# Rescheduling of the late input-spectrum transforms among the convolution-kernel table products, on the tensor and scalar engines

A Trainium2 kernel in raw Bass, reviewed for correctness before it was run.

## The reference

~~~python
import numpy as np
import jax
import jax.numpy as jnp
def _softmax(x, axis=-1):
    return jax.nn.softmax(x, axis=axis)
def _gelu(x):
    return jax.nn.gelu(x, approximate=True)
def _silu(x):
    return jax.nn.silu(x)
def _sigmoid(x):
    return jax.nn.sigmoid(x)
def _layernorm(x, axis=-1, eps=1e-05):
    m = jnp.mean(x, axis=axis, keepdims=True)
    v = jnp.var(x, axis=axis, keepdims=True)
    return (x - m) / jnp.sqrt(v + eps)
def _scatter_add(tgt, idx, src, axis=0):
    return tgt.at[idx].add(src)
def _segment_sum(src, seg, n):
    return jax.ops.segment_sum(src, seg, n)
kernel_name = 'mk_prb_d2_jaxref_r8_fef1eb'
def setup_inputs(seed: int=0):
    np.random.seed(seed)
    _w = jnp.asarray
    def _L0_attn_setup():
        import jax, jax.numpy as jnp
        import numpy as np
        B, L, H, N = (4, 512, 128, 64)
        LN_EPS = 1e-05
        def _s4d_kernel(log_A_real, A_imag, C_re, C_im, log_dt, length):
            A = -jnp.exp(log_A_real) + 1j * A_imag
            dt = jnp.exp(log_dt)[:, None]
            dtA = dt * A
            C = C_re + 1j * C_im
            Ct = C * (jnp.exp(dtA) - 1.0) / A
            l = jnp.arange(length, dtype=jnp.float32)
            V = jnp.exp(dtA[:, :, None] * l[None, None, :])
            K = 2.0 * jnp.real(jnp.einsum('hn,hnl->hl', Ct, V))
            return K
        key = jax.random.key(seed)
        ks = jax.random.split(key, 6)
        x = jax.random.normal(ks[0], (B, L, H), dtype=jnp.float32)
        log_A_real = jnp.log(0.5 * jnp.ones((H, N), dtype=jnp.float32))
        A_imag = jnp.broadcast_to(jnp.pi * jnp.arange(N, dtype=jnp.float32), (H, N))
        C_re = jax.random.normal(ks[1], (H, N), dtype=jnp.float32) * 0.5
        C_im = jax.random.normal(ks[2], (H, N), dtype=jnp.float32) * 0.5
        u = jax.random.uniform(ks[3], (H,), dtype=jnp.float32)
        log_dt = u * (jnp.log(0.1) - jnp.log(0.001)) + jnp.log(0.001)
        D = jax.random.normal(ks[4], (H,), dtype=jnp.float32)
        ln_w = jnp.ones((H,), dtype=jnp.float32)
        ln_b = jnp.zeros((H,), dtype=jnp.float32)
        return {'x': x, 'log_A_real': log_A_real, 'A_imag': A_imag, 'C_re': C_re, 'C_im': C_im, 'log_dt': log_dt, 'D': D, 'ln_w': ln_w, 'ln_b': ln_b}
    _L0_attn_in = _L0_attn_setup()
    def _L0_ffn_setup():
        import jax, jax.numpy as jnp
        import numpy as np
        EMB_DIM = 128
        HIDDEN = int(2 / 3 * 4 * EMB_DIM)
        NUM_EXPERTS = 8
        TOP_K = 2
        B, S = (4, 128)
        key = jax.random.key(seed)
        ks = jax.random.split(key, 5)
        sc = 1.0 / np.sqrt(EMB_DIM)
        sh = 1.0 / np.sqrt(HIDDEN)
        return {'x': jax.random.normal(ks[0], (B, S, EMB_DIM), dtype=jnp.float32), 'Wg': jax.random.normal(ks[1], (NUM_EXPERTS, EMB_DIM), dtype=jnp.float32) * sc, 'W1': jax.random.normal(ks[2], (NUM_EXPERTS, HIDDEN, EMB_DIM), dtype=jnp.float32) * sc, 'W2': jax.random.normal(ks[3], (NUM_EXPERTS, HIDDEN, EMB_DIM), dtype=jnp.float32) * sc, 'W3': jax.random.normal(ks[4], (NUM_EXPERTS, EMB_DIM, HIDDEN), dtype=jnp.float32) * sh}
    _L0_ffn_in = _L0_ffn_setup()
    def _L1_attn_setup():
        import jax, jax.numpy as jnp
        import numpy as np
        OUT_DIM = 128
        key = jax.random.key(seed)
        k1, k2, k3, k4 = jax.random.split(key, 4)
        B, N, D = (4, 256, 128)
        s = 1.0 / np.sqrt(D)
        return {'x': jax.random.normal(k1, (B, N, D), dtype=jnp.float32), 'W_query': jax.random.normal(k2, (D, OUT_DIM), dtype=jnp.float32) * s, 'W_key': jax.random.normal(k3, (D, OUT_DIM), dtype=jnp.float32) * s, 'W_value': jax.random.normal(k4, (D, OUT_DIM), dtype=jnp.float32) * s}
    _L1_attn_in = _L1_attn_setup()
    def _L1_ffn_setup():
        import jax, jax.numpy as jnp
        import numpy as np
        MAX_THRESHOLD = 0.125
        key = jax.random.key(seed)
        ks = jax.random.split(key, 5)
        B, S, D, FF, E = (2, 256, 128, 512, 8)
        sd = 1.0 / np.sqrt(D)
        sf = 1.0 / np.sqrt(FF)
        return {'inputs': jax.random.normal(ks[0], (B, S, D), dtype=jnp.float32), 'Wg': jax.random.normal(ks[1], (D, E), dtype=jnp.float32) * sd, 'bg': jnp.zeros((E,), dtype=jnp.float32), 'Wt': jax.random.normal(ks[2], (D, 1), dtype=jnp.float32) * sd, 'bt': jnp.zeros((1,), dtype=jnp.float32), 'W1': jax.random.normal(ks[3], (E, D, FF), dtype=jnp.float32) * sd, 'b1': jnp.zeros((E, FF), dtype=jnp.float32), 'W2': jax.random.normal(ks[4], (E, FF, D), dtype=jnp.float32) * sf, 'b2': jnp.zeros((E, D), dtype=jnp.float32)}
    _L1_ffn_in = _L1_ffn_setup()
    _d = {'L0_attn_x': _L0_attn_in['x'], 'L0_attn_log_A_real': _L0_attn_in['log_A_real'], 'L0_attn_A_imag': _L0_attn_in['A_imag'], 'L0_attn_C_re': _L0_attn_in['C_re'], 'L0_attn_C_im': _L0_attn_in['C_im'], 'L0_attn_log_dt': _L0_attn_in['log_dt'], 'L0_attn_D': _L0_attn_in['D'], 'L0_attn_ln_w': _L0_attn_in['ln_w'], 'L0_attn_ln_b': _L0_attn_in['ln_b'], 'L0_ffn_Wg': _L0_ffn_in['Wg'], 'L0_ffn_W1': _L0_ffn_in['W1'], 'L0_ffn_W2': _L0_ffn_in['W2'], 'L0_ffn_W3': _L0_ffn_in['W3'], 'L1_attn_W_query': _L1_attn_in['W_query'], 'L1_attn_W_key': _L1_attn_in['W_key'], 'L1_attn_W_value': _L1_attn_in['W_value'], 'L1_ffn_Wg': _L1_ffn_in['Wg'], 'L1_ffn_bg': _L1_ffn_in['bg'], 'L1_ffn_Wt': _L1_ffn_in['Wt'], 'L1_ffn_bt': _L1_ffn_in['bt'], 'L1_ffn_W1': _L1_ffn_in['W1'], 'L1_ffn_b1': _L1_ffn_in['b1'], 'L1_ffn_W2': _L1_ffn_in['W2'], 'L1_ffn_b2': _L1_ffn_in['b2']}
    _x0 = _d['L0_attn_x']
    _d['L0_attn_x'] = jax.random.normal(jax.random.fold_in(jax.random.key(seed), 1), (4, 1024, 128), dtype=_x0.dtype)
    del _x0
    return _d
def reference(L0_attn_x, L0_attn_log_A_real, L0_attn_A_imag, L0_attn_C_re, L0_attn_C_im, L0_attn_log_dt, L0_attn_D, L0_attn_ln_w, L0_attn_ln_b, L0_ffn_Wg, L0_ffn_W1, L0_ffn_W2, L0_ffn_W3, L1_attn_W_query, L1_attn_W_key, L1_attn_W_value, L1_ffn_Wg, L1_ffn_bg, L1_ffn_Wt, L1_ffn_bt, L1_ffn_W1, L1_ffn_b1, L1_ffn_W2, L1_ffn_b2):
    def _L0_attn_ref(x, log_A_real, A_imag, C_re, C_im, log_dt, D, ln_w, ln_b):
        import jax, jax.numpy as jnp
        import numpy as np
        B, L, H, N = (4, 512, 128, 64)
        LN_EPS = 1e-05
        def _s4d_kernel(log_A_real, A_imag, C_re, C_im, log_dt, length):
            A = -jnp.exp(log_A_real) + 1j * A_imag
            dt = jnp.exp(log_dt)[:, None]
            dtA = dt * A
            C = C_re + 1j * C_im
            Ct = C * (jnp.exp(dtA) - 1.0) / A
            l = jnp.arange(length, dtype=jnp.float32)
            V = jnp.exp(dtA[:, :, None] * l[None, None, :])
            K = 2.0 * jnp.real(jnp.einsum('hn,hnl->hl', Ct, V))
            return K
        b, length, h = x.shape
        K = _s4d_kernel(log_A_real, A_imag, C_re, C_im, log_dt, length)
        n = 2 * length
        Xf = jnp.fft.rfft(x, n=n, axis=1)
        Kf = jnp.fft.rfft(K, n=n, axis=1)
        y = jnp.fft.irfft(Xf * Kf.T[None, :, :], n=n, axis=1)[:, :length, :]
        z = y + x * D[None, None, :]
        r = x + z
        mu = jnp.mean(r, axis=-1, keepdims=True)
        var = jnp.var(r, axis=-1, keepdims=True)
        out = (r - mu) * jax.lax.rsqrt(var + LN_EPS) * ln_w + ln_b
        return out
    def _L0_ffn_ref(x, Wg, W1, W2, W3):
        import jax, jax.numpy as jnp
        import numpy as np
        EMB_DIM = 128
        HIDDEN = int(2 / 3 * 4 * EMB_DIM)
        NUM_EXPERTS = 8
        TOP_K = 2
        B, S = (4, 128)
        gate_logits = jnp.einsum('bsd,ed->bse', x, Wg)
        top_v, top_i = jax.lax.top_k(gate_logits, TOP_K)
        mask = jnp.any(top_i[..., :, None] == jnp.arange(NUM_EXPERTS), axis=-2)
        sparse_logits = jnp.where(mask, gate_logits, -jnp.inf)
        gating = jax.nn.softmax(sparse_logits, axis=-1)
        h1 = jnp.einsum('bsd,ehd->bseh', x, W1)
        h2 = jnp.einsum('bsd,ehd->bseh', x, W2)
        hidden = jax.nn.silu(h1) * h2
        expert_out = jnp.einsum('bseh,edh->bsed', hidden, W3)
        return jnp.einsum('bsed,bse->bsd', expert_out, gating)
    def _L1_attn_ref(x, W_query, W_key, W_value):
        import jax, jax.numpy as jnp
        import numpy as np
        OUT_DIM = 128
        q = jnp.einsum('bnd,de->bne', x, W_query)
        k = jnp.einsum('bnd,de->bne', x, W_key)
        v = jnp.einsum('bnd,de->bne', x, W_value)
        sqrt_d = jnp.sqrt(jnp.asarray(OUT_DIM, dtype=jnp.float32))
        scores = jnp.einsum('bie,bje->bij', q, k) / sqrt_d
        attn = jax.nn.softmax(scores, axis=1)
        return jnp.einsum('bij,bie->bje', attn, v)
    def _L1_ffn_ref(inputs, Wg, bg, Wt, bt, W1, b1, W2, b2):
        import jax, jax.numpy as jnp
        import numpy as np
        MAX_THRESHOLD = 0.125
        x = inputs.reshape(-1, inputs.shape[-1])
        gate = jax.nn.softmax(x @ Wg + bg, axis=-1)
        thr = jax.nn.sigmoid(x @ Wt + bt) * MAX_THRESHOLD
        adapted = gate - thr
        mask = (adapted >= 0).astype(x.dtype)
        w = adapted * mask
        s = jnp.sum(w, axis=-1, keepdims=True)
        s = jnp.where(s == 0, jnp.ones_like(s), s)
        w = w / s
        h = jax.nn.gelu(jnp.einsum('td,edf->etf', x, W1) + b1[:, None, :])
        eo = jnp.einsum('etf,efd->etd', h, W2) + b2[:, None, :]
        out = jnp.einsum('te,etd->td', w, eo)
        return out.reshape(inputs.shape)
    x = L0_attn_x
    xn = _layernorm(x, axis=-1)
    x = x + _L0_attn_ref(xn, L0_attn_log_A_real, L0_attn_A_imag, L0_attn_C_re, L0_attn_C_im, L0_attn_log_dt, L0_attn_D, L0_attn_ln_w, L0_attn_ln_b) + _L0_ffn_ref(xn, L0_ffn_Wg, L0_ffn_W1, L0_ffn_W2, L0_ffn_W3)
    xn = _layernorm(x, axis=-1)
    x = x + _L1_attn_ref(xn, L1_attn_W_query, L1_attn_W_key, L1_attn_W_value) + _L1_ffn_ref(xn, L1_ffn_Wg, L1_ffn_bg, L1_ffn_Wt, L1_ffn_bt, L1_ffn_W1, L1_ffn_b1, L1_ffn_W2, L1_ffn_b2)
    return x
_drawn_inputs = setup_inputs
def setup_inputs(seed=0):
    import zlib
    import numpy as np
    out = dict(_drawn_inputs(seed))
    spreads = {'L0_attn_log_A_real': (-0.6931471824645996, 0.6),
     'L0_attn_ln_w': (1.0, 0.2),
     'L0_attn_ln_b': (0.0, 0.1),
     'L1_ffn_bg': (0.0, 0.365),
     'L1_ffn_b1': (0.0, 0.372),
     'L1_ffn_b2': (0.0, 0.1)}
    factors = {}
    for name, (base, spread) in spreads.items():
        noise = np.random.default_rng([zlib.crc32(name.encode()), seed]).standard_normal(out[name].shape)
        drawn = base * np.exp(spread * noise) if base else spread * noise
        out[name] = jnp.asarray(drawn.astype(out[name].dtype))
    for name, factor in factors.items():
        out[name] = (out[name] * factor).astype(out[name].dtype)
    return out
~~~

## The kernel before

This version passed the check below.

Parts that the change does not touch are left out, as marked.

~~~python
import math
from contextlib import ExitStack
import numpy as np
import concourse.bass as bass
from concourse import mybir
F32 = mybir.dt.float32
F32R = mybir.dt.float32r
ALU = mybir.AluOpType
ACT = mybir.ActivationFunctionType
AX = mybir.AxisListType
B, L, H = 4, 1024, 128
N = 64
P = 128
G = L // P
W = B * P
E = 8
HID0 = 341
J0 = -(-HID0 // P)
HID1 = 512
J1 = HID1 // P
LN_EPS = 1e-5
THRESHOLD = 0.125
T = G * B
NC = (2 * B * L - E) // W + E
HALF0 = J0 * P
WA, WD = 2 * HALF0, J0 * P
MIN_PAIRS, MAX_PAIRS = (2 * B * L // W - 2) // 2, (NC - 3) // 2
SURE_CHUNKS = 3 + 2 * MIN_PAIRS
assert NC % 2 == 1
GW = 10
UN1 = E * J1
STAGES = 3
STEPS = 20
PAIR = 2 * STEPS + 8
STATIC_PAIRS = MIN_PAIRS - 2
TURNS = 1 + 2 * STATIC_PAIRS + 4
PER_CHUNK, EARLY = 6, 12
SM = 8
BLOCKS = 4
POSITION_BANK = (0, 1, 2, 3, 4, 5, 7, 3)
BATCHES = ((0, 1), (1, 2), (2, 4), (4, 6), (6, G))
MAGIC_ROOT = 1597463007.0
RW = P + 1
SCALE = float(1.0 / np.sqrt(np.float32(H)))
LO = 32
NB = 10
HH = H // 2
CH = 16
HC = HH // 2
LEAD = G - 1
KC = HH // CH
HG = 4
C = 512
CT = C // P
M = C // P
HM = M // 2
HF = C // 2
MAGIC = 1.5 * 2.0 ** 23
MAGIC_13 = 1.5 * 2.0 ** 10
TWO_PI = 6.283185
INV_2PI = 1.0 / (2.0 * math.pi)
INV_2PI_HI = float(np.round(INV_2PI * 2 ** 14) / 2 ** 14)
INV_2PI_LO = INV_2PI - INV_2PI_HI
LN2_HI = 355.0 / 512.0
LN2_LO = math.log(2.0) - LN2_HI
class Tally:
    def __init__(self, sem):
        self.sem, self.n = sem, 0
    def mark(self, instruction):
        instruction.then_inc(self.sem, 1)
        self.n += 1
        return self.n
def program(nc, x, state_params, log_dt, skip, ln_w, wg0, w0, lag_row, prefix,
            dft_fwd, dft_inv, wqk_t, wv, wg1, gate_bias, w1_1, b1, w2_1, b2, out):
    ctx = ExitStack()
    with ctx:
        def sb(name, shape, dt=F32):
            return ctx.enter_context(nc.sbuf_tensor(name, shape, dt))
        def sem(name):
            return ctx.enter_context(nc.semaphore(name))
        gates_dram = nc.dram_tensor("gates_dram", (T, E, P), F32).ap()
        x_slots = nc.dram_tensor("x_slots", (NC * W, H), F32).ap()
        y_slots = nc.dram_tensor("y_slots", (NC * W, H), F32).ap()
        w0_split = nc.dram_tensor("w0_split", (E, P, J0, 2, 2 * P), F32).ap()
        WCOLS = 2 * E * HID1
        ws_hi = sb("ws_hi", [P, P], F32R)
        ws_lo = sb("ws_lo", [P, P], F32R)
        wv_sb = sb("wv_sb", [P, P])
        wg1_parts = sb("wg1_parts", [P, 2, GW], F32R)
        xn = sb("xn", [P, T, RW])
        acc = sb("acc", [P, G, W])
        gate2 = sb("gate2", [P, T])
        slot = sb("slot", [P, 2, T], mybir.dt.int32)
        pairs = sb("pairs", [P, 1], mybir.dt.int32)
        first_blocks = sb("first_blocks", [P, 1], mybir.dt.int32)
        expert_of = sb("expert_of", [P, NC], mybir.dt.int32)
        ident = sb("ident", [P, P])
        stats = sb("stats", [P, 2 * B, 6])
        eps = sb("eps", [P, 2])
        bias1 = sb("bias1", [P, GW])
        vec_rows = sb("vec_rows", [P, 2, P])
        b1_sb = sb("b1_sb", [P, E * J1])
        b2_sb = sb("b2_sb", [P, E])
        mid1 = sb("mid1", [P, 3, T])
        mid1_mv = sb("mid1_mv", [P, T, 2])
        phase = ExitStack()
        def tmp(name, shape, dt=F32):
            return phase.enter_context(nc.sbuf_tensor(name, shape, dt))
        mv = tmp("mv", [P, G * B, 2])
        rstd = tmp("rstd", [P, G * B])
        shift0 = tmp("shift0", [P, G * B])
        newton = tmp("newton", [P, G * B])
        consts = tmp("consts", [P, LO + NB + E + E * E])
        count_up = consts[:, 0:LO]
        base_lags = consts[:, LO:LO + NB]
        rev = consts[:, LO + NB:LO + NB + E]
        upto = consts[:, LO + NB + E:].rearrange("p (e f) -> p e f", e=E)
        wg0_sb = tmp("wg0_sb", [P, E])
        small = tmp("small", [P, 4, HH])
        ks = tmp("ks", [P, 24, HH])
        exp2 = tmp("exp2", [P, 2 * HH], mybir.dt.int32)
        th_hi = tmp("th_hi", [P, HH], F32R)
        route = tmp("route", [P, 4, E])
        slot_f = tmp("slot_f", [P, 2, T])
        expert_f = tmp("expert_f", [P, NC])
        base = tmp("base", [P, 7, NB, HH])
        low = tmp("low", [P, 2, HH, LO])
# ... lines 128 to 182 left out
        gs = tmp("gs", [P, 2, G * B])
        gates_turned = tmp("gates_turned", [P, len(BATCHES), P])
        gate_row1 = tmp("gate_row1", [P, 4, W])
        part1 = tmp("part1", [P, 2, W])
# ... lines 187 to 214 left out
        ps = ctx.enter_context(nc.psum_tensor("ps", [P, 8, W], F32))
# ... lines 216 to 228 left out
        ranked = sem("ranked")
        slots_done = sem("slots_done")
        block_in = [sem(f"block_in{i}") for i in range(BLOCKS)]
        blocks_done = sem("blocks_done")
# ... lines 233 to 247 left out
        k_mm_done = sem("k_mm_done")
        k_copied = sem("k_copied")
        place_done = sem("place_done")
        w0_hi_done = sem("w0_hi_done")
# ... lines 252 to 344 left out
        def all_chunks(engine, body):
            body(0, 0, 0, 3, 0)
            for i in range(STATIC_PAIRS):
                body(2 * i + 1, i, 1, 3, 2 * i + 1)
                body(2 * i + 2, i + 1, 0, 3, 2 * i + 2)
            engine.wait_ge(slots_done, 3)
            n = engine.value_load(pairs[0:1, 0:1], min_val=1, max_val=MAX_PAIRS - MIN_PAIRS + 1)
            q, k = 2 * STATIC_PAIRS + 1, STATIC_PAIRS
# ... lines 353 to 359 left out
        def spectrum(n):
            return n // 8, n // 4 % 2, n // 2 % 2, n % 2
        turn_bank = lambda g: 7 if g in (1, 2, 4, 6) else 6
        is_first = lambda q: isinstance(q, int) and q == 0
        down_bank = lambda g, e: 6 if is_first(g) and e == 2 else 4 + e % 2
        is_at = lambda g, u, g_, u_: isinstance(g, int) and (g, u) == (g_, u_)
        k_bank = lambda c: 6 - 2 * (c % 2)
# ... lines 367 to 374 left out
        def uv_after(n):
            m = 4 * (n // G + 1) + n % G // 2
            return m if n % 2 == 1 and m < 4 * B else None
        def u_before(k):
            b, i = uv_piece(k + 5)
            return 4 * b + min(i, 1) + 1 if b < B else None
        def u_dst(m, u):
            b, i = uv_piece(m)
# ... lines 383 to 394 left out
        def _(sp):
# ... lines 396 to 443 left out
            for s in range(2):
                sp.wait_ge(w0_stored[s], 16 * E // 2)
            sp.wait_ge(slots_done, 3)
            for q in range(2):
                e = expert(q)
# ... lines 449 to 501 left out
            y_store(final_chunk, 0)
            for n in range(TURNS, len(pieces1)):
                piece_load(n)
            sp.wait_ge(y_stored[1], half * 16)
# ... lines 506 to 539 left out
        def _(pool):
# ... lines 541 to 556 left out
            pool.wait_ge(blanks_out, 16 * (-(-NC // 2) + 1))
            pool.wait_ge(slots_done, 3)
            pool.wait_ge(xn_ready, G)
            BT = T // BLOCKS
# ... lines 561 to 570 left out
            for b in range(B):
                for k in range(2):
                    gather(gate_row1[:, k, b * P:(b + 1) * P], b, k, first_y_in)
            pool.wait_ge(w1_lo_done, len(pieces1))
            for g in range(1, G):
                if g == 2:
                    pool.wait_ge(hid1_lo_done, 4)
                if g >= 3:
                    pool.wait_ge(hid1_lo_done, 16 * (g - 2) - 2)
                    pool.wait_ge(both_added, g - 2)
                for k in range(2):
                    for b in range(B):
                        gather(rows_y[:, g % 2, k, b], g * B + b, k, rows_y_in[g % 2])
        @block.scalar
        def _(act_e):
            copy = lambda dst, src: nc.scalar.activation(dst, src, ACT.Copy)
            def root0(half):
                t = slice(half * T // 2, (half + 1) * T // 2)
                act_e.wait_ge(stats_done, half + 1)
                nc.scalar.activation(rstd[:, t], mv[:, t, 1], ACT.Sqrt, bias=eps[:, 0:1]).then_inc(root_done, 1)
            def normalise0(g):
                act_e.wait_ge(scale0_ready, g // 4 + 1)
                for t in range(g * B, (g + 1) * B):
                    last = nc.scalar.activation(xn[:, t, 0:P], xn[:, t, 0:P], ACT.Identity, bias=shift0[:, t:t + 1],
                                                scale=rstd[:, t:t + 1])
                last.then_inc(xn_ready, 1)
            def xt_copy(g):
                act_e.wait_ge(xt_done, g + 1)
                copy(xt[:, g % 2], ps[:, g % 2]).then_inc(xt_copied, 1)
            def spectrum_copy(n):
                c, m, part_, odd = spectrum(n)
                act_e.wait_ge(spectra_mm, n + 1)
                copy(z[:, m + HM * odd, c, part_], ps[:, n % 4]).then_inc(spectra_copied, 1)
            xt_copy(0)
            xt_copy(1)
            act_e.wait_ge(qk_mm, 1)
            copy(ws_hi[:], ps[:, 4, 0:P]).then_inc(ws_hi_done, 1)
            root0(0)
            for g in range(2, 4):
                xt_copy(g)
            for g in range(4):
                normalise0(g)
                xt_copy(g + 4)
            root0(1)
            act_e.wait_ge(decay_done, 1)
            nc.scalar.activation(ks[:, 5], ks[:, 4], ACT.Tanh, scale=0.5).then_inc(trig_done, 1)
            nc.scalar.activation(ks[:, 6], ks[:, 4], ACT.Exp).then_inc(trig_done, 1)
            act_e.wait_ge(phase_done, 1)
            nc.scalar.activation(ks[:, 7], ks[:, 12], ACT.Sin, scale=TWO_PI).then_inc(trig_done, 1)
            nc.scalar.activation(ks[:, 8], ks[:, 12], ACT.Sin, scale=TWO_PI / 2).then_inc(trig_done, 1)
            for g in range(4, 6):
                normalise0(g)
            for n in range(2):
                spectrum_copy(n)
            act_e.wait_ge(counted, 1)
            copy(counts[:], ps[:, 6, 0:2 * P].rearrange("p (a t) -> p a t", a=2)).then_inc(counts_copied, 1)
            for g in range(6, G):
                normalise0(g)
            act_e.wait_ge(top2_done, 1)
            nc.scalar.activation(p2, m2, ACT.Exp).then_inc(top2_exp_done, 1)
            for n in range(2, 6):
                spectrum_copy(n)
            act_e.wait_ge(ws_in, 32)
            copy(wg1_parts[:, 0], wsmall[:]).then_inc(ws_hi_done, 1)
            def w0_high(e):
                act_e.wait_ge(wraw_in[e % 2], 16 * (e // 2 + 1))
                if e >= 2:
                    act_e.wait_ge(w0_stored[e % 2], 16 * (e // 2))
                copy(wc[:, e % 2, :, 0], wraw[:, e % 2].rearrange("p (j w) -> p j w", j=J0)).then_inc(w0_hi_done, 1)
            def k_copy(c):
                for half in range(2):
                    g = (half * KC + c) * CH // HG
                    act_e.wait_ge(k_mm_done, 2 * c + half + 1)
                    copy(k_out[:, g:g + CH // HG], ps[:, k_bank(c) + half].rearrange("p (i w) -> p i w", w=P)).then_inc(k_copied, 1)
            for e in range(2):
                w0_high(e)
            act_e.wait_ge(decay_done, 2)
            nc.scalar.activation(base[:, 3], base[:, 3], ACT.Exp).then_inc(base_done, 1)
            act_e.wait_ge(phase_done, 2)
            nc.scalar.activation(base[:, 4], base[:, 0], ACT.Sin, scale=TWO_PI).then_inc(base_done, 1)
            nc.scalar.activation(base[:, 5], base[:, 0], ACT.Sin, scale=TWO_PI / 2).then_inc(base_done, 1)
            act_e.wait_ge(base_done, 3)
            nc.scalar.activation(base[:, 5], base[:, 5], ACT.Square).then_inc(base_done, 1)
            for n in range(6, 16 - KC // 2):
                if n == 8:
                    w0_high(2)
                spectrum_copy(n)
            w0_high(3)
            act_e.wait_ge(blanks_out, 16 * (-(-NC // 2) + 1))
            for c in range(KC):
                if 1 <= c <= KC // 2:
                    spectrum_copy(15 - KC // 2 + c)
                k_copy(c)
                if c < 2:
                    for e in range(2 * c + 4, 2 * c + 6):
                        w0_high(e)
            for i in range(2):
                act_e.wait_ge(k_t_done, i + 1)
                copy(k_t.rearrange("p t (g a) -> p a g t", a=HG)[:, 2 * i:2 * i + 2],
                     ps[:, 2 * i:2 * i + 2, 0:2 * P].rearrange("p a (g t) -> p a g t", t=G)).then_inc(k_t_copied, 1)
            for n in range(4):
                m, odd = divmod(n, 2)
                act_e.wait_ge(khat_mm, n + 1)
                copy(khat[:, m + HM * odd].rearrange("p (c r) h -> p r c h", c=2),
                     ps[:, 4 + n].rearrange("p (r c h) -> p r c h", r=2, c=2)).then_inc(khat_copied, 1)
            def input_high(q, s):
                act_e.wait_ge(xct_done, q + 1)
                copy(xct_hi[:, s], ps[:, 6]).then_inc(xct_hi_done, 1)
            def gate_half(q, s, j):
                f, r = width0(j), (s + j) % 2
                act_e.wait_ge(up_done, q * J0 + j + 1)
                nc.scalar.activation(act[0:f, r], ps[0:f, r], ACT.Silu).then_inc(act_done, 1)
            def output(q, k, s):
                act_e.wait_ge(chunk_done, q + 1)
                if not is_first(k):
                    act_e.wait_ge(y_stored[s], k * 16)
                copy(yo[:, s].rearrange("p t h -> p (t h)"), ps[:, 4 + s]).then_inc(y_copied, 1)
            def chunk_act(q, k, s, left, turn):
                gate_half(q, s, 2)
                if is_first(q):
                    input_high(1, 1)
                else:
                    output(q - 1, k - (1 - s), 1 - s)
                if left:
                    gate_half(q + 1, 1 - s, 0)
                    gate_half(q + 1, 1 - s, 1)
                if left >= 2:
                    input_high(q + 2, s)
                if turn:
                    weights_high(turn - 1)
            def weights_high(n):
                _, _, col, cols = pieces1[n]
                act_e.wait_ge(wst1_in[n % STAGES], 16 * (n // STAGES + 1))
                copy(w_hi[:, col:col + cols], wst1[:, n % STAGES, 0:cols]).then_inc(w1_hi_done, 1)
            act_e.wait_ge(rows_in, 80)
            input_high(0, 0)
            nc.scalar.activation(newton[:, 0:1], eps[:, 0:1], ACT.Silu)
            gate_half(0, 0, 0)
            gate_half(0, 0, 1)
            final_chunk, half = all_chunks(act_e, chunk_act)
            output(final_chunk, half, 0)
            def root(first, end, signal, stats_ready, n):
                t = slice(first * B, end * B)
                act_e.wait_ge(stats_ready, n)
                nc.scalar.activation(mid1[:, 0, t], mid1_mv[:, t, 1], ACT.Sqrt, bias=eps[:, 0:1]).then_inc(signal, 1)
            def normalised(dst, src, g, ready, n, signal):
                act_e.wait_ge(ready, n)
                for b in range(B):
                    t = slice(g * B + b, g * B + b + 1)
                    last = nc.scalar.activation(dst[:, b], src[:, b], ACT.Identity, bias=mid1[:, 2, t], scale=mid1[:, 0, t])
                last.then_inc(signal, 1)
            def pair_normalised(i):
                for g in (2 * i, 2 * i + 1):
                    normalised(rows3(g), for_batch(ps[:, POSITION_BANK[g]]), g, norm1_ready, i + 1, norm1_done)
            def gate_exp(batch):
                t = slice(BATCHES[batch][0] * B, BATCHES[batch][1] * B)
                act_e.wait_ge(gate_soft, batch + 1)
                nc.scalar.activation(gl[:, t, 0:E], gl[:, t, 0:E], ACT.Exp).then_inc(gate_exp_done, 1)
                nc.scalar.activation(gl[:, t, E:E + 1], gl[:, t, E:E + 1], ACT.Tanh, scale=0.5).then_inc(gate_exp_done, 1)
            for i in range(G // 2):
                if i == 2:
                    act_e.wait_ge(norm1_done, 1)
                    root(0, 1, root2_done, mid_stats2, 1)
                    normalised(for_batch(xn1[:, xn1_slot(0)]), rows3(0), 0, norm2_ready, 1, xn1_done)
                root(2 * i, 2 * i + 2, root1_done, mid_stats, 2 * i + 2)
                if i == 0:
                    for n in range(TURNS - 1, len(pieces1)):
                        weights_high(n)
                if i == 2:
                    act_e.wait_ge(xt1_done, 1)
                    copy(xt1_hi[:, 0], ps[:, 6]).then_inc(xt1_hi_done, 1)
                if i == 3:
                    gate_exp(0)
                else:
                    pair_normalised(i)
            def u_high(m):
# ... lines 747 to 786 left out
            for n in range(B * G):
# ... lines 788 to 790 left out
                if uv_after(n) is not None:
                    (u_high if uv_after(n) % 4 < 2 else v_high)(uv_after(n))
                if n + 2 < B * G:
                    softmax_exp(n + 2)
# ... lines 795 to 797 left out
        def _(dve):
# ... lines 799 to 802 left out
            K = lambda i: ks[:, i]
# ... lines 804 to 816 left out
            def moments0(g, signal=False):
# ... lines 818 to 823 left out
                if signal:
                    last.then_inc(stats_done, 1)
                else:
                    step.mark(last)
            def scale0(half):
# ... lines 829 to 833 left out
            X, NN, R, PP = pair(1), pair(5), pair(7), pair(9)
# ... lines 835 to 975 left out
            R_ = lambda i: route[:, i]
# ... lines 977 to 995 left out
            need(v)
            nc.vector.tensor_copy(slot[:], slot_f[:]).then_inc(slots_done, 1)
            v3 = step.mark(ts(R_(3)[:, 0:1], R_(1)[:, E - 1:E], 0.5, -1.25 - (MIN_PAIRS - 1), mul, add))
            v2 = step.mark(tt(done, count_up[:, 0:NC].unsqueeze(2).broadcast_to((P, NC, E)),
# ... lines 1000 to 1002 left out
            need(v3)
            nc.vector.tensor_copy(pairs[:], R_(3)[:, 0:1]).then_inc(slots_done, 1)
            v = step.mark(nc.vector.reduce_sum(expert_f[:], done, AX.X))
            need(v)
            ts(expert_of[:], expert_f[:], float(E - 1), None, ALU.min).then_inc(slots_done, 1)
            reach = R_(2)[:, 0:BLOCKS - 1]
            v = step.mark(ts(reach, rank[:, T // BLOCKS::T // BLOCKS, 0], float(W), None, ALU.is_lt))
# ... lines 1010 to 1019 left out
            FH, FL, AR, CTR, CTI = K(15), K(16), K(4), K(19), K(22)
# ... lines 1021 to 1045 left out
            def doublings(d):
                hs = slice(d * HC, (d + 1) * HC)
                re, im, g0, g1 = low[:, 0, hs], low[:, 1, hs], high[:, 0, hs], high[:, 1, hs]
                for n in range(5):
# ... lines 1050 to 1053 left out
                    if n == 0:
# ... lines 1055 to 1060 left out
                        need(v)
                    else:
                        step.mark(tt(tmp_(0), re[:, :, a], c, mul))
                        step.mark(tt(tmp_(1), im[:, :, a], s, mul))
# ... lines 1065 to 1077 left out
                    if n < 4:
                        v = step.mark(tt(g1[:, :, b_], tmp_(6), tmp_(7), sub))
                        need(v)
                    else:
                        need(v)
                        tt(g1[:, :, b_], tmp_(6), tmp_(7), sub).then_inc(tables_done, 1)
# ... lines 1084 to 1100 left out
            T_ = lambda i: prod[:, i]
# ... lines 1102 to 1112 left out
            def product(i):
                p, j = divmod(i, PAIR)
                t, n = divmod(j, STEPS) if j < 2 * STEPS else (2, j - 2 * STEPS)
                m = p + HM * t
                Z = lambda c, ri: z[:, m, c, ri]
                K_ = lambda kind: khat[:, m, kind].unsqueeze(1).broadcast_to((P, B, P))
# ... lines 1119 to 1122 left out
                if t == 2:
                    c, a = divmod(n, 4)
                    here, there = z[:, p, c, a % 2], z[:, p + HM, c, a % 2]
                    if a < 2:
                        op = tt(there, here, there, (sub, add)[a])
                    else:
                        done(n - 1)
                        op = stt(here, here, 2.0, there, mul, sub)
# ... lines 1131 to 1142 left out
                elif n < 18:
                    done(14 + 2 * (n - 16))
                    a = 2 * (n - 16)
                    op = tt(T_(a), T_(a), T_(a + 1), (sub, add)[n - 16])
                else:
                    done(n - 1)
                    a = 2 * (n - 18)
# ... lines 1150 to 1161 left out
            def khat_parts():
                need(step.n)
                for m in range(M):
                    o_re, o_im = (sub, add) if m in (0, M - 1) else (add, sub)
                    v = step.mark(tt(khat[:, m, 0], khat[:, m, 0], vec_rows[:, 0], add))
                    need(v)
# ... lines 1168 to 1170 left out
            def chunk_hidden(q, k, s, left, turn):
                first = EARLY + (turn or 0) * PER_CHUNK
                steps = range(first, min(first + PER_CHUNK, 2 * PAIR)) if turn is not None else ()
                hidden(q, s, 2)
                if is_first(q):
# ... lines 1176 to 1241 left out
            def add_choice(g, k, rows_):
                for b in range(B):
                    t = g * B + b
                    gate = gate2[:, t:t + 1] if k else xn[:, t, P:P + 1]
                    last = stt(xn[:, t, 0:P], rows_[:, b], gate, xn[:, t, 0:P], mul, add)
                return last
# ... lines 1248 to 1268 left out
            def scale_rows(g):
                if g < G - 2:
                    dve.wait_ge(norm1_done, g + 1)
                else:
                    dve.wait_ge(norm1_last, 2)
                tt(rows3(g), rows3(g), vec_rows[:, 1].unsqueeze(1).broadcast_to((P, B, P)), mul).then_inc(scaled_done, 1)
# ... lines 1275 to 1360 left out
            pair_factors(0)
            for n in range(TURNS - 1, len(pieces1)):
                weights_low(n)
            residual(2)
# ... lines 1365 to 1381 left out
            def weigh1(g, e):
                dve.wait_ge(gate1_in[e % 4], 16 * (2 * g + e // 4 + 1))
                dve.wait_ge(expert1_done, g * E + e + 1)
                if e == 1 and not is_first(g):
                    dve.wait_ge(join1_done, g * (E - 1))
                to = part1[:, e % 2] if e else acc[:, bass.ds(g, 1), :].rearrange("p a w -> p (a w)")
                stt(to, ps[:, down_bank(g, e)], b2_sb[:, e:e + 1], gate_row1[:, e % 4], add, mul).then_inc(part1_done, 1)
            def join1(g, e):
# ... lines 1390 to 1393 left out
                if e == E - 1 and not is_first(g):
                    dve.wait_ge(final_done, g)
                tt(joined1[:] if e == E - 1 else a, a, part1[:, e % 2], add).then_inc(join1_done, 1)
            def add_final(g):
                dve.wait_ge(final_done, g + 1)
# ... lines 1399 to 1522 left out
            def hidden1(g):
                for u in range(UN1):
# ... lines 1525 to 1527 left out
                    if is_first(g):
# ... lines 1529 to 1534 left out
                        elif e >= 3 and j == 3:
                            join1(0, e - 1)
                    else:
                        to, ex = (g, e - 1) if e else (g - 1, E - 1)
                        if j == 2:
                            weigh1(to, ex)
# ... lines 1541 to 1562 left out
            def turned_low(n):
                for a in range(2):
                    dve.wait_ge(pt_hi_done, 2 * n + a + 1)
                    tt(turned_dst(pt_lo, n, a), turned_src(a), turned_dst(pt_hi, n, a).bitcast(F32), sub).then_inc(pt_lo_done, 1)
            v_low(2)
            inverse_sum(0)
            for n in range(B * G):
                if n + 2 < B * G:
                    row_max(n + 2)
                if n + 1 < B * G:
                    inverse_sum(n + 1)
                if n % 2 == 0 and n >= 4:
                    attention_sum(n // 2 - 2)
                turned_low(n)
                if n == 0:
                    add_final(G - 1)
                    v_low(3)
                if uv_after(n) is not None:
                    (u_low if uv_after(n) % 4 < 2 else v_low)(uv_after(n))
            for k in range(2):
                attention_sum(B * G // 2 - 2 + k)
        @block.tensor
        def _(pe):
            mm = nc.tensor.matmul
            def three(dst, a_hi, a_lo, b_hi, b_lo, first=True, last=True):
                mm(dst, a_lo, b_hi, start=first, stop=False)
                mm(dst, a_hi, b_lo, start=False, stop=False)
                return mm(dst, a_hi, b_hi, start=False, stop=last)
            pe.wait_ge(ident_done, 1)
            pe.wait_ge(wg0_in, 16)
            mm(ps[:, 4, P:P + E], ones[:], wg0_sb[:], start=True, stop=True).then_inc(wsum_done, 1)
            def logits(g):
                pe.wait_ge(xt_copied, g + 1)
                for b in range(B):
                    o = ps[:, 5, (g * B + b) * E:(g * B + b + 1) * E]
                    last = mm(o, xt[:, g % 2, b * P:(b + 1) * P], wg0_sb[:], start=True, stop=True)
                last.then_inc(logits_done, 1)
            for g in range(G):
                pe.wait_ge(group_in[g], 16)
                for b in range(B):
                    last = nc.tensor.transpose(ps[:, g % 2, b * P:(b + 1) * P], xn[:, g * B + b, 0:P], ident[:])
                last.then_inc(xt_done, 1)
                if g == 1:
                    pe.wait_ge(wqk_in, 16)
                    mm(ps[:, 4, 0:P], wqk_sb[:, 0], wqk_sb[:, 1], start=True, stop=True).then_inc(qk_mm, 1)
                if g >= 1:
                    logits(g - 1)
            logits(G - 1)
            def spectra(numbers):
                for n in numbers:
                    c, m, part_, odd = spectrum(n)
                    if n >= 4:
                        pe.wait_ge(spectra_copied, n - 3)
                    elif n < 2:
                        pe.wait_ge(xt_copied, G - 1 + n)
                    if n % 8 == 0:
                        pe.wait_ge(xn_ready, 4 * (c + 1))
                    for i in range(2):
                        t = 2 * odd + i
                        last = mm(for_batch(ps[:, n % 4]), fwd0[:, t, part_, m * P:(m + 1) * P], rows3(c * CT + t),
                                  start=(i == 0), stop=(i == 1))
                    last.then_inc(spectra_mm, 1)
            pe.wait_ge(fwd0_in, 16)
            spectra(range(3))
            pe.wait_ge(member_done, 1)
            pe.wait_ge(ws_lo_done, 1)
            pe.wait_ge(ident_done, 2)
            chosen = member.rearrange("p t e -> p (t e)")
            for a in range(2):
                last = mm(ps[:, 6, a * P:(a + 1) * P], chosen[:, a * P:(a + 1) * P], ones[:], start=True, stop=True)
            last.then_inc(counted, 1)
            pe.wait_ge(counts_copied, 1)
            for a in range(2):
                mm(ps[:, 7, 0:T * E + E], counts[:, a], prefix_sb[:, a], start=(a == 0), stop=False)
            mm(ps[:, 7, 0:T * E], before[:], chosen, start=False, stop=True).then_inc(ranked, 1)
            spectra(range(3, 16 - KC // 2))
            for c in range(KC):
                if 1 <= c <= KC // 2:
                    spectra([15 - KC // 2 + c])
                pe.wait_ge(tables_done, c // 2 + 1)
                pe.wait_ge(k_copied, 2 * c - 2) if c >= 2 else pe.wait_ge(slots_done, 3)
                for i in range(CH // HG):
                    heads = slice(c * CH + i * HG, c * CH + (i + 1) * HG)
                    for part_ in range(2):
                        for half in range(2):
                            states = slice(half * N, (half + 1) * N)
                            factors = (a[states, part_, heads].rearrange("p h l -> p (h l)") for a in (low, high))
                            last = mm(ps[:, k_bank(c) + half, i * P:(i + 1) * P], *factors, start=(part_ == 0), stop=(part_ == 1))
                            if part_ and i == CH // HG - 1:
                                last.then_inc(k_mm_done, 1)
            pe.wait_ge(place_done, 1)
            pe.wait_ge(k_copied, 2 * KC)
            pe.wait_ge(spectra_copied, 16)
            for a in range(HG):
                block = slice(a * LO, (a + 1) * LO)
                for i in range(HG):
                    last = mm(ps[:, a, 0:2 * P], place[block, (3 - i) * LO:(7 - i) * LO],
                              k_out[block, :, a * LO + i * G:a * LO + (i + 1) * G],
                              start=(i == 0), stop=(i == HG - 1))
                if a % 2:
                    last.then_inc(k_t_done, 1)
            pe.wait_ge(k_t_copied, 2)
            k_halves = k_t.rearrange("p (c t) h -> p t c h", c=2)
            for n in range(4):
                m, odd = divmod(n, 2)
                for part_ in range(2):
                    for i in range(2):
                        last = mm(ps[:, 4 + n, part_ * 2 * P:(part_ + 1) * 2 * P],
                                  fwd0[:, 2 * odd + i, part_, m * P:(m + 1) * P],
                                  k_halves[:, 2 * odd + i], start=(i == 0), stop=(i == 1))
                last.then_inc(khat_mm, 1)
            def turn_inputs(q, k, s):
                pe.wait_ge(xc_in[s], (k + 1) * 16)
                for t in range(4):
                    last = nc.tensor.transpose(ps[:, 6, t * P:(t + 1) * P], xc[:, s, t, 0:P], ident[:])
                last.then_inc(xct_done, 1)
            def up(q, s, j):
                f, r = width0(j), (s + j) % 2
                for bank, col in ((r, 0), (2 + r, P)):
                    last = three(ps[0:f, bank], wc[:, s, j, 0, col:col + f], wc[:, s, j, 1, col:col + f], xct_hi[:, s], xct_lo[:, s])
                last.then_inc(up_done, 1)
            def down(q, k, s, j):
                f = width0(j) + (j == J0 - 1)
                pe.wait_ge(hid_done, q * J0 + j + 1)
                if j == 0:
                    pe.wait_ge(w_down_in[s], (k + 1) * 16)
                    if is_first(q):
                        pe.wait_ge(ones_row_done, 1)
                    elif not is_at(q, 0, 1, 0):
                        pe.wait_ge(y_copied, q - 1)
                for t in range(4):
                    tokens = slice(t * P, (t + 1) * P)
                    last = mm(ps[:, 4 + s, tokens], hid[0:f, j, tokens], wd[0:f, s, j * P:(j + 1) * P],
                              start=(j == 0 and t == 0), stop=(j == J0 - 1 and t == 3))
                if j == J0 - 1:
                    last.then_inc(chunk_done, 1)
            def chunk_products(q, k, s, left, turn):
                pe.wait_ge(hid_done, q * J0 + 1)
                pe.wait_ge(w_up_in[s][2], (k + 1) * 16)
                up(q, s, 2)
                down(q, k, s, 0)
                if is_first(q):
                    down(q, k, s, 1)
                    down(q, k, s, 2)
                    turn_inputs(1, 0, 1)
                if left:
                    pe.wait_ge(hid_done, q * J0 + 2)
                    pe.wait_ge(xct_lo_done, q + 2)
                    pe.wait_ge(w_up_in[1 - s][0], (k + s + 1) * 16)
                    up(q + 1, 1 - s, 0)
                if not is_first(q):
                    down(q, k, s, 1)
                if left:
                    pe.wait_ge(hid_done, q * J0 + 3)
                    pe.wait_ge(w_up_in[1 - s][1], (k + s + 1) * 16)
                    up(q + 1, 1 - s, 1)
# ... lines 1719 to 1791 left out
            def next_groups(g, u):
# ... lines 1793 to 1826 left out
                if at(G - 1, 14):
                    pe.wait_ge(gates1_copied, len(BATCHES))
                    pe.wait_ge(ws_lo_done, 1)
                    u_product(0)
# ... lines 1831 to 1851 left out
            def experts1(g, last=False):
                for u in range(UN1):
# ... lines 1854 to 1862 left out
                    next_groups(g, u)
            pe.wait_ge(w1_lo_done, len(pieces1))
            for u in range(3):
                up1(0, u)
            for g in range(G):
                experts1(g, last=(g == G - 1))
            def u_piece(m):
                if m >= 6:
                    pe.wait_ge(attended_done, 2 * (m - 5))
                else:
                    pe.wait_ge(uv_lo_done, 2 if m == 4 else 5)
                u_product(m)
            def scores(n):
# ... lines 1876 to 1880 left out
            def turn_probabilities(n):
                pe.wait_ge(exp1_done, n + 1)
                for a in range(2):
                    pe.wait_ge(pt_lo_done, 2 * n - 1 + a) if n else pe.wait_ge(part1_done, G * E - 1 + a)
                    for t in range(4):
                        last = nc.tensor.transpose(ps[:, 4 + a, t * P:(t + 1) * P],
                                                   prob[:, n % 2, (4 * a + t) * P:(4 * a + t + 1) * P], ident[:])
                    last.then_inc(pt_done, 1)
            def attend(k, half):
# ... lines 1890 to 1892 left out
                if half == 0:
                    pe.wait_ge(pv_copied, k) if k else pe.wait_ge(added_done, G)
                for t in range(4 * half, 4 * half + 4):
                    s = xn1_slot(t)
# ... lines 1897 to 1927 left out
def kernel(**inputs):
# ... lines 1929 to 1932 left out
    aps = {n: nc.dram_tensor(n, a.shape, F32, kind="ExternalInput").ap() for n, a in arrays.items()}
    out = nc.dram_tensor("out", (B, L, H), F32, kind="ExternalOutput").ap()
# ... lines 1935 to 1973 left out
~~~

## The change

The sixteen input-spectrum products and the chunked products that build the state-space convolution kernel share the tensor engine, and the scalar engine evacuates both. The change replaces the fixed placement of the last spectra with an explicit table, `LATE_SPECTRA`, that names which spectrum runs ahead of which chunk. Four spectra instead of two are held back to fill gaps while the tables are doubled. Each chunk after the first now also waits until the previous chunk's product has been copied out of PSUM.

~~~diff
--- before.py
+++ after.py
@@ -48,8 +48,9 @@
 CH = 16
 HC = HH // 2
 LEAD = G - 1
 KC = HH // CH
+LATE_SPECTRA = {1: 12, 2: 13, 5: 14, 6: 15}
 HG = 4
 C = 512
 CT = C // P
 M = C // P
@@ -650,17 +651,17 @@
             nc.scalar.activation(base[:, 4], base[:, 0], ACT.Sin, scale=TWO_PI).then_inc(base_done, 1)
             nc.scalar.activation(base[:, 5], base[:, 0], ACT.Sin, scale=TWO_PI / 2).then_inc(base_done, 1)
             act_e.wait_ge(base_done, 3)
             nc.scalar.activation(base[:, 5], base[:, 5], ACT.Square).then_inc(base_done, 1)
-            for n in range(6, 16 - KC // 2):
+            for n in range(6, 16 - len(LATE_SPECTRA)):
                 if n == 8:
                     w0_high(2)
                 spectrum_copy(n)
             w0_high(3)
             act_e.wait_ge(blanks_out, 16 * (-(-NC // 2) + 1))
             for c in range(KC):
-                if 1 <= c <= KC // 2:
-                    spectrum_copy(15 - KC // 2 + c)
+                if c in LATE_SPECTRA:
+                    spectrum_copy(LATE_SPECTRA[c])
                 k_copy(c)
                 if c < 2:
                     for e in range(2 * c + 4, 2 * c + 6):
                         w0_high(e)
@@ -1634,14 +1635,14 @@
             pe.wait_ge(counts_copied, 1)
             for a in range(2):
                 mm(ps[:, 7, 0:T * E + E], counts[:, a], prefix_sb[:, a], start=(a == 0), stop=False)
             mm(ps[:, 7, 0:T * E], before[:], chosen, start=False, stop=True).then_inc(ranked, 1)
-            spectra(range(3, 16 - KC // 2))
+            spectra(range(3, 16 - len(LATE_SPECTRA)))
             for c in range(KC):
-                if 1 <= c <= KC // 2:
-                    spectra([15 - KC // 2 + c])
+                if c in LATE_SPECTRA:
+                    spectra([LATE_SPECTRA[c]])
                 pe.wait_ge(tables_done, c // 2 + 1)
-                pe.wait_ge(k_copied, 2 * c - 2) if c >= 2 else pe.wait_ge(slots_done, 3)
+                pe.wait_ge(k_copied, 2 * c) if c >= 1 else pe.wait_ge(slots_done, 3)
                 for i in range(CH // HG):
                     heads = slice(c * CH + i * HG, c * CH + (i + 1) * HG)
                     for part_ in range(2):
                         for half in range(2):
~~~

## The check

The check is the build for the chip, then a run in the instruction-level simulator with its race detector on. The run must end, and the outputs must be finite and agree with the reference within bounds. The ways it can end:

A. it passes
B. a data race: two accesses to the same memory (SBUF, PSUM or DRAM) that nothing orders, a PSUM bank conflict among them
C. a semaphore race: a wait that different increments can meet, or an increment or clear that is not ordered with a wait and can change what the wait sees
D. deadlock or hang: instructions wait on each other for ever, whether the build finds the cycle, the simulator stops, or the run times out
E. NaN or inf turns up in an output or on the way
F. wrong values: finite, but they differ from the reference by more than the check allows
G. a read of memory that was never written or still holds another tile's data, or an access out of bounds
H. the build refuses the kernel: no space, an operand or instruction that the hardware rules do not allow, or a check of the builder such as low-precision accumulation
I. the chip stops the program with an error

## The review, before the run

**Trip counts of the changed loops (highest risk).** `B, L, H = 4, 1024, 128` gives `HH = 64`. With `CH = 16`, `KC = HH // CH` is 4, so `for c in range(KC)` visits c = 0, 1, 2, 3 on both engines. The diff changes neither `CH` nor `KC`.

Before:
- The main run on PE was `range(3, 14)`, after `spectra(range(3))`.
- The loop added `15 - 2 + c` for c = 1 and 2, which is 14 and 15.
- All 16 spectra were issued and copied.

After:
- `LATE_SPECTRA = {1: 12, 2: 13, 5: 14, 6: 15}` has length 4, so the main runs end at 11: `range(3, 12)` on PE and `range(6, 12)` on ACT.
- In the loop, c = 1 issues 12 and c = 2 issues 13.
- Keys 5 and 6 are never reached, so spectra 14 and 15 are neither multiplied nor copied.
- The keys would fit a loop of eight chunks, but this one has four.

**`spectra_copied` and `spectra_mm`.** Each `spectrum_copy` increments `spectra_copied` once. ACT runs numbers 0–1, 2–5, 6–11, 12 and 13, so the count stops at 14. After the chunk loop PE executes `pe.wait_ge(spectra_copied, 16)`, which cannot be met. The visible code has no other incrementer, and the earlier version reached exactly 16 from these same places.

PE therefore never issues the `place` products, and `k_t_done` stays 0. ACT then stops at `act_e.wait_ge(k_t_done, i + 1)`, so `khat_copied` never arrives. The products, the inverse transform and the output cannot proceed.

ACT skips the same two numbers as PE, so ACT itself does not stall on `spectra_mm`. The stall is at PE's total.

**Does anything fail earlier?**
- Spectrum 12 uses bank 0 and waits for `spectra_copied >= 9`, which is the copy of spectrum 8 from that bank. Spectrum 13 uses bank 1 and waits for 10. Both are safe.
- ACT's `spectrum_copy(12)` waits for `spectra_mm >= 13`. PE issues that product at the head of c = 1, before its new `k_copied` wait. There is no cycle.
- The new wait `k_copied, 2 * c` needs 2, 4 and 6 at c = 1, 2 and 3. `k_copy(c - 1)` supplies them and needs only `k_mm_done` from the previous chunk. It is stricter than before and satisfiable. It serialises chunks despite the alternating banks of `k_bank` (6/7, then 4/5).
- At c = 1 the wait on `slots_done >= 3` is gone, but PE passed it at c = 0. Banks 4 and 5 remain protected by program order.
- `tables_done, c // 2 + 1` is unchanged and needs at most 2.
- `w0_high(4)` to `w0_high(7)` still run at c = 0 and 1, with their waits untouched.
- Moving copies 12 and 13 after the `blanks_out` wait delays them. The khat products that the consumers of `z` need come after the stuck wait.

**Data.** The parts of `z` for c = 1, m = 1, part 1 (both parities) are never written by these copies. A later product would read memory missing its spectra, but PE stops before khat exists, so this should not be seen first. Shapes, dtypes and operand rules are unchanged, since every call is of an existing kind. A missing dictionary key raises nothing, because the code tests `if c in LATE_SPECTRA`, so the build has no reason to object.

**Least trusted place.** The keys of `LATE_SPECTRA` against `range(KC)`, together with `pe.wait_ge(spectra_copied, 16)`. The Trainium skill's page "Debugging Trainium Hangs" lists an unsatisfiable semaphore wait among the usual causes of a hang, and 14 against 16 is that case.

Chances: A 1%, B 2%, C 1%, D 93%, E 0.5%, F 0.5%, G 1%, H 0.5%, I 0.5%.

Forecast: D.

## The result

The version deadlocked.

~~~text
DeadlockException: Deadlock detected!
simulate(): machine quiescent with 58 timeline(s) still parked — deadlock:
  core 0 I-1559: parked on SemWait { wait: SyncWait { sync_type: semaphore, id: 165, ant_name: Some("y_all"), wait_mode: sem_ge_imm, wait_value: Some(2), wait_reg: None }, receive_overhead_ns: 8 }
  core 0 I-1913: parked on SemWait { wait: SyncWait { sync_type: semaphore, id: 185, ant_name: Some("k_t_done"), wait_mode: sem_ge_imm, wait_value: Some(1), wait_reg: None }, receive_overhead_ns: 8 }
  core 0 I-1915: parked on DeviceAcquire { device: Engine { engine: Activation, component: WAIT_STAGE }, role: OTHER, parts: DeviceParts { mask: 65535, mode: 0 } }
  core 0 I-1917: parked on DeviceAcquire { device: Engine { engine: Activation, component: WAIT_STAGE }, role: OTHER, parts: DeviceParts { mask: 65535, mode: 0 } }
  core 0 I-1919: parked on DeviceAcquire { device: Engine { engine: Activation, component: WAIT_STAGE }, role: OTHER, parts: DeviceParts { mask: 65535, mode: 0 } }
  core 0 I-1921: parked on DeviceAcquire { device: Engine { engine: Activation, component: WAIT_STAGE }, role: OTHER, parts: DeviceParts { mask: 65535, mode: 0 } }
  core 0 I-1923: parked on DeviceAcquire { device: Engine { engine: Activation, component: WAIT_STAGE }, role: OTHER, parts: DeviceParts { mask: 65535, mode: 0 } }
  core 0 I-1925: parked on DeviceAcquire { device: Engine { engine: Activation, component: WAIT_STAGE }, role: OTHER, parts: DeviceParts { mask: 65535, mode: 0 } }
  core 0 I-200: parked on SemWait { wait: SyncWait { sync_type: semaphore, id: 187, ant_name: Some("khat_mm"), wait_mode: sem_ge_imm, wait_value: Some(4), wait_reg: None }, receive_overhead_ns: 0 }
  core 0 I-3796: parked on SemWait { wait: SyncWait { sync_type: semaphore, id: 192, ant_name: Some("spectra_copied"), wait_mode: sem_ge_imm, wait_value: Some(16), wait_reg: None }, receive_overhead_ns: 7 }
  core 0 I-3797: parked on DeviceAcquire { device: Engine { engine: DVE, component: WAIT_STAGE }, role: OTHER, parts: DeviceParts { mask: 65535, mode: 0 } }
  core 0 I-3799: parked on DeviceAcquire { device: Engine { engine: DVE, component: WAIT_STAGE }, role: OTHER, parts: DeviceParts { mask: 65535, mode: 0 } }
  core 0 I-3801: parked on DeviceAcquire { device: Engine { engine: DVE, component: WAIT_STAGE }, role: OTHER, parts: DeviceParts { mask: 65535, mode: 0 } }
  core 0 I-3802: parked on DeviceAcquire { device: Engine { engine: DVE, component: WAIT_STAGE }, role: OTHER, parts: DeviceParts { mask: 65535, mode: 0 } }
[cut]
~~~

## The repair

A later version passed the same check. Against the failing version:

~~~diff
--- before.py
+++ after.py
@@ -43,19 +43,18 @@
 RW = P + 1
 SCALE = float(1.0 / np.sqrt(np.float32(H)))
 LO = 32
 NB = 10
 HH = H // 2
 CH = 16
 HC = HH // 2
 LEAD = G - 1
 KC = HH // CH
-LATE_SPECTRA = {1: 12, 2: 13, 5: 14, 6: 15}
 HG = 4
 C = 512
 CT = C // P
 M = C // P
 HM = M // 2
 HF = C // 2
 MAGIC = 1.5 * 2.0 ** 23
 MAGIC_13 = 1.5 * 2.0 ** 10
 TWO_PI = 6.283185
@@ -646,27 +645,26 @@
             for e in range(2):
                 w0_high(e)
             act_e.wait_ge(decay_done, 2)
             nc.scalar.activation(base[:, 3], base[:, 3], ACT.Exp).then_inc(base_done, 1)
             act_e.wait_ge(phase_done, 2)
             nc.scalar.activation(base[:, 4], base[:, 0], ACT.Sin, scale=TWO_PI).then_inc(base_done, 1)
             nc.scalar.activation(base[:, 5], base[:, 0], ACT.Sin, scale=TWO_PI / 2).then_inc(base_done, 1)
             act_e.wait_ge(base_done, 3)
             nc.scalar.activation(base[:, 5], base[:, 5], ACT.Square).then_inc(base_done, 1)
-            for n in range(6, 16 - len(LATE_SPECTRA)):
+            for n in range(6, 16 - KC):
                 if n == 8:
                     w0_high(2)
                 spectrum_copy(n)
             w0_high(3)
             act_e.wait_ge(blanks_out, 16 * (-(-NC // 2) + 1))
             for c in range(KC):
-                if c in LATE_SPECTRA:
-                    spectrum_copy(LATE_SPECTRA[c])
+                spectrum_copy(16 - KC + c)
                 k_copy(c)
                 if c < 2:
                     for e in range(2 * c + 4, 2 * c + 6):
                         w0_high(e)
             for i in range(2):
                 act_e.wait_ge(k_t_done, i + 1)
                 copy(k_t.rearrange("p t (g a) -> p a g t", a=HG)[:, 2 * i:2 * i + 2],
                      ps[:, 2 * i:2 * i + 2, 0:2 * P].rearrange("p a (g t) -> p a g t", t=G)).then_inc(k_t_copied, 1)
             for n in range(4):
@@ -1630,25 +1628,25 @@
             pe.wait_ge(ident_done, 2)
             chosen = member.rearrange("p t e -> p (t e)")
             for a in range(2):
                 last = mm(ps[:, 6, a * P:(a + 1) * P], chosen[:, a * P:(a + 1) * P], ones[:], start=True, stop=True)
             last.then_inc(counted, 1)
             pe.wait_ge(counts_copied, 1)
             for a in range(2):
                 mm(ps[:, 7, 0:T * E + E], counts[:, a], prefix_sb[:, a], start=(a == 0), stop=False)
             mm(ps[:, 7, 0:T * E], before[:], chosen, start=False, stop=True).then_inc(ranked, 1)
-            spectra(range(3, 16 - len(LATE_SPECTRA)))
+            spectra(range(3, 16 - KC))
             for c in range(KC):
-                if c in LATE_SPECTRA:
-                    spectra([LATE_SPECTRA[c]])
                 pe.wait_ge(tables_done, c // 2 + 1)
-                pe.wait_ge(k_copied, 2 * c) if c >= 1 else pe.wait_ge(slots_done, 3)
+                pe.wait_ge(k_copied, 2 * c - 2) if c >= 2 else pe.wait_ge(slots_done, 3)
                 for i in range(CH // HG):
+                    if i == CH // HG // 2:
+                        spectra([16 - KC + c])
                     heads = slice(c * CH + i * HG, c * CH + (i + 1) * HG)
                     for part_ in range(2):
                         for half in range(2):
                             states = slice(half * N, (half + 1) * N)
                             factors = (a[states, part_, heads].rearrange("p h l -> p (h l)") for a in (low, high))
                             last = mm(ps[:, k_bank(c) + half, i * P:(i + 1) * P], *factors, start=(part_ == 0), stop=(part_ == 1))
                             if part_ and i == CH // HG - 1:
                                 last.then_inc(k_mm_done, 1)
             pe.wait_ge(place_done, 1)
~~~

## Which parts matter

Each of these was run through the same check:

- only the part of the repair at lines 655 to 655 (from `for n in range(6, 16 - len(LATE_SPECTRA)):`) of the failing version: deadlocked, as before
- only the part of the repair at lines 662 to 663 (from `if c in LATE_SPECTRA:`) of the failing version: deadlocked, as before
- only the part of the repair at lines 1639 to 1646 (from `spectra(range(3, 16 - len(LATE_SPECTRA)))`) of the failing version: deadlocked, as before
- the repair without its part at lines 52 to 52 (from `LATE_SPECTRA = {1: 12, 2: 13, 5: 14, 6: 15}`) of the failing version: passed the check

## Why

**The fault.** The lines at fault are the table `LATE_SPECTRA = {1: 12, 2: 13, 5: 14, 6: 15}` and the loops that use it. With `HH = 64` and `CH = 16`, `KC = HH // CH` is 4, so both engines' `for c in range(KC)` visits 0 to 3. Keys 5 and 6 are never met.

The main runs nevertheless stop at `16 - len(LATE_SPECTRA)`, which is 12. The length counts all four entries, but the loop uses two. The tensor engine issues spectra 0–11, 12 and 13, and the scalar engine copies the same fourteen. Spectra 14 and 15 are lost on both sides.

**How the message comes about.** `spectra_copied` rises by one per `spectrum_copy` and stops at 14.

- In the tensor engine's code, the chunk loop comes first, then `pe.wait_ge(spectra_copied, 16)`, then the `place` products that raise `k_t_done`.
- In the scalar engine's code, the chunk loop comes first, then `act_e.wait_ge(k_t_done, i + 1)`. No `spectrum_copy` is printed after that loop.

The tensor engine waits for increments that no remaining printed instruction gives. The scalar engine waits for `k_t_done` behind it. The root is therefore a missing increment and not a bad order of two waits. The tool lists a wait on each of these semaphores: `spectra_copied` with value 16 and `k_t_done` with value 1. `khat_mm` with value 4 follows, since the khat products come later still in the tensor engine's code.

**What cures it.** The repair issues spectrum `16 - KC + c` in every trip, on both engines. Trips 0 to 3 give 12, 13, 14 and 15, so the total is 16 again. This is a cure: the missing products are computed and evacuated, and the wait for 16 is untouched.

The two loop changes are needed together, as the runs show:

- Scalar part alone (lines 662–663): deadlocked. By count, the scalar engine copies 12 and 13 and then needs `spectra_mm >= 15` at c = 2. The tensor engine reaches only 14 and stops at c = 3 on `k_copied >= 6`.
- Tensor part alone (lines 1639–1646): deadlocked. By count, all sixteen products are issued, but the scalar engine still copies fourteen.
- Line 655 alone: deadlocked. `16 - KC` equals `16 - len(LATE_SPECTRA)`, both 12, so it changes no value.

**What has no part.** Keeping line 52 in the repaired kernel passed, so an unused table is harmless.

Inside the tensor part, the return from `k_copied, 2 * c` to `2 * c - 2` was not run on its own. By count the stricter wait can be met: it asks for 2, 4 and 6, and `k_copy(c - 1)` supplies them. Placing the spectrum halfway through a chunk was likewise not run apart. It looks like a matter of timing.

A smaller repair is to use the keys 0, 1, 2 and 3 for 12 to 15 and leave the loops alone. By count it should serve; not run.

**Not settled.** The entry that waits for 16 (I-3796) is followed by entries parked on the DVE wait stage. It may be a vector-engine wait in lines left out, with the tensor engine's own entry in the cut part. The waiter on `khat_mm` (I-200) and the one on `y_all` are not in the printed code either. The visible scalar wait for `khat_mm` 4 comes after its stalled `k_t_done` wait.

## On a chip

It would do harm on a chip: two products and their copies are not in the instruction streams, so the semaphore stays at 14 and the wait for 16 never ends. This rests on the code and on the Trainium skill's page "Debugging Trainium Hangs", which names unsatisfiable semaphore waits among the kernel-level causes of a hang; no chip run is shown.

## The review in hindsight

The review chose D and named the cause. The step that decided it was computing `KC` as 4 and listing the trips: "Keys 5 and 6 are never reached, so spectra 14 and 15 are neither multiplied nor copied." It then compared the total of 14 with `pe.wait_ge(spectra_copied, 16)` and followed the stall to `k_t_done`, which the tool also reports.

It also checked that the stricter `k_copied` wait can be met, and so did not blame the more conspicuous changed wait. The run of the tensor part alone restores the old wait and still deadlocks, which agrees.

One limit: "The stall is at PE's total" names a single waiter. The report's entry for value 16 is followed by entries parked on the DVE wait stage, so another engine may wait for the same count in lines left out. That does not change the cause.

## What to carry to other kernels

When a schedule moves into a table keyed by loop index, check every key against the loop's real range with the constants worked out. If the table's length also sets how much work is held back, count the work that the loop really issues, because an entry never met drops that work without a build error. Sum the increments on each semaphore over all trips and compare with the largest wait. When one engine produces and another evacuates, correct both sides: here either side's loop change alone still deadlocked.
